# Two linear-attention blocks with batch normalization over eight 48 by 48 images

A Trainium2 kernel in raw Bass, and a series of changes to it. Each change is traced through the code, then its result is given.

The kernel runs three phases over eight images, with the order between engines set by explicit semaphores. In `phase_l0` the tensor engine forms keys, token-major values and queries, a context and the `x1` sums in PSUM. Operands are split into a float32r high half and a low remainder, and `product3` multiplies them in three matmuls. `phase_l1` walks six units of eight convolution groups per image, while masked products, denominators, normalization and outputs of the current and previous image are interleaved across the engines. `phase_out` folds the batch statistics into a scale and shift and adds the stored `x1`.

## The inputs

The reference program's inputs, by name, type and shape:

~~~text
x: float32 [8, 256, 48, 48]
L0_conv_Wk: float32 [256, 256]
L0_conv_bk: float32 [256]
L0_conv_Wq: float32 [256, 256]
L0_conv_bq: float32 [256]
L0_conv_Wv: float32 [256, 256]
L0_conv_bv: float32 [256]
L0_conv_Wp: float32 [256, 256]
L0_conv_bp: float32 [256]
L1_conv_w_qkv: float32 [768, 256]
L1_conv_w_dw: float32 [768, 1, 5, 5]
L1_conv_w_pw: float32 [96, 8, 8]
L1_conv_w_proj: float32 [256, 512]
L1_conv_bn_gamma: float32 [256]
L1_conv_bn_beta: float32 [256]
~~~

## The kernel

This version passes the check below. Parts that the changes do not touch are left out, as marked.

~~~python
from contextlib import ExitStack
import concourse.bass as bass
from concourse import mybir
from concourse.alu_op_type import AluOpType as ALU
ACT = mybir.ActivationFunctionType
F32 = mybir.dt.float32
F32R = mybir.dt.float32r
AX = mybir.AxisListType
P = 128
NIMG, C, H, W = 8, 256, 48, 48
HW = H * W
CT = C // P
CHUNK = 8 * W
NCH = HW // CHUNK
HEADS0, HD0 = 8, 32
PAIR = 2 * P
NPAIR = HW // PAIR
DIM, SCALE5 = 8, 5
NU = 6
PARTS = (1, 2, 1, 2, 0, 0)
HALVES = (0, 0, 1, 1, 0, 1)
EPS_ATT, EPS_BN = 1e-15, 1e-5
NG = 8
PY, PX = H // 2, W // 4
PLANE = PY * PX
ROW = PX + 1
PADDED = (PY + 1) * ROW
COLUMNS = (2, 3, 0, 1)
NB = 16
HB = NB // 2
KROWS = 3
OUTS = DIM * NG
WINDOW = PY * ROW
DT, AG = -(-NG * PADDED // P), HW // (2 * P)
DG = -(-DT // 2)
QPAD = DT * P
PRODUCTS = ((0, 0, 0), (0, 1, 0), (2, 0, 1), (2, 1, 1))
SEG = (0, None, DG, 2 * DG)
NTR = 2 * DG
SPIN = HW // 2
SPINS = [[lane // 16 * 16 + 2 * k + lane % 2 for lane in range(32)] for k in range(DIM)]
def slot_of(product):
    _, source, half = PRODUCTS[product]
    return 2 * source + half
def wait_count(eng, sem, value):
    if isinstance(value, int) and value <= 0:
        return
    eng.wait_ge(sem, value)
# ... lines 49 to 63 left out
def phase_l0(nc, dram, sem):
    with ExitStack() as ctx:
        def sb(name, shape, dtype=F32):
            return ctx.enter_context(nc.sbuf_tensor(name, shape, dtype))
        def ps(name, shape):
            return ctx.enter_context(nc.psum_tensor(name, shape, F32))
# ... lines 70 to 97 left out
        ep = ps("ep", [P, 2, 512])
        def ebank(n):
            return ep[:, n % 2, :].rearrange("p (t c) -> p t c", t=2)
        (w_in, wkqv_in, w_hi, w_lo, x_in0, x_in1, x_out0, x_out1, hi_ready, lo_ready, k_filled, k_freed, nmax_ready, exp_done,
         qv_filled, v_done, q_added, e_filled, e_freed, ctx_step, ctx_masked, rk_ready, m_filled, mthi_ready, mtlo_ready, qnlo_ready, q_maxed,
         q_shifted, q_exp, q_summed, q_recip, q_ready, x_filled, x1_done) = (
            sem(f"l0_{n}") for n in (
# ... lines 105 to 108 left out
        NW = 5
        NE = 2 * NPAIR
        NK = CT * NCH
        PIECES = 4
        PIECE = HW // PIECES
        x_first = [sem(f"l0_x_first{s}") for s in range(PIECES)]
        def piece(array, par, s):
            return array[:, par, :, s * PIECE:(s + 1) * PIECE]
        def split_input(eng, par, it):
            eng.wait_ge(x_in[1 - par], (it + 1) * 16)
            return 1 - par
        block = ctx.enter_context(nc.Block())
        @block.sync
        def _(sp):
            sp.dma_start(wkqv[:], dram["wkqv"]).then_inc(wkqv_in, 16)
            for s in range(PIECES):
                sp.dma_start(piece(xs, 0, s), dram["x"][0][:, :, s * PIECE:(s + 1) * PIECE]).then_inc(x_first[s], 16)
            for dst, name in ((wp, "wp"), (bqv, "bqv"), (bkp, "bkp"), (ident, "ident"), (mask32, "mask32")):
                sp.dma_start(dst[:], dram[name]).then_inc(w_in, 16)
            sp.dma_start(xs[:, 1], dram["x"][1]).then_inc(x_in[1], 16)
            for it in range(0, NIMG // 2 - 1):
                for par in range(2):
                    written = settle(sp, (2 * it + par + 1) * NPAIR)
                    stored = settle(sp, (it + 1) * 16)
                    here = settle(sp, 2 * it + par)
                    there = settle(sp, 2 * it + par + 2)
                    sp.wait_ge(x1_done, written)
                    sp.dma_start(image_of(dram["x1"], here),
                                 xs[:, par]).then_inc(x_out[par], 16)
                    sp.wait_ge(x_out[par], stored)
                    sp.dma_start(xs[:, par], image_of(dram["x"], there)).then_inc(x_in[par], 16)
            for par in range(2):
                n = NIMG - 2 + par
                sp.wait_ge(x1_done, (n + 1) * NPAIR)
                sp.dma_start(dram["x1"][n], xs[:, par]).then_inc(x_out[par], 16)
            for par in range(2):
                sp.wait_ge(x_out[par], 16 * NIMG // 2)
        @block.tensor
        def _(pe):
            pe.wait_ge(w_in, 16 * NW)
            pe.wait_ge(w_hi, 1)
            pe.wait_ge(w_lo, 1)
            def product3(out, left, right, start, stop):
                (lhi, llo), (rhi, rlo) = left, right
                nc.tensor.matmul(out, lhi, rhi, start=start, stop=False, skip_group_check=True)
                nc.tensor.matmul(out, lhi, rlo, start=False, stop=False, skip_group_check=True)
                return nc.tensor.matmul(out, llo, rhi, start=False, stop=stop, skip_group_check=True)
            def image(n, par):
                def x_part(kc, first, size):
                    return tuple(x[:, par, kc, first:first + size] for x in (xhi, xlo))
                def w_part(kc, first, size):
                    return tuple(w[:, kc, first:first + size] for w in (whi, wlo))
                def key_group(g):
                    m, c = g // NCH, g % NCH
                    if g < 2:
                        wait_count(pe, x1_done, n * NPAIR - 1 + g)
                    else:
                        pe.wait_ge(k_freed, n * NK + g - 1)
                    for kc in range(CT):
                        mm = product3(kx[:, (g + 1) % 2, :CHUNK], w_part(kc, m * P, P), x_part(kc, c * CHUNK, CHUNK),
                                      kc == 0, kc == CT - 1)
                    mm.then_inc(k_filled, 1)
                def token_major(g):
                    wait_count(pe, v_done, n * NPAIR + g - 1)
                    wait_count(pe, q_added, n * NPAIR + g - 1)
                    for t in range(2):
                        for kc in range(CT):
                            mm = product3(qv[:, 2 * (g % 2) + t, :], x_part(kc, (2 * g + t) * P, P),
                                          w_part(kc, C, 2 * C), kc == 0, kc == CT - 1)
                    mm.then_inc(qv_filled, 1)
                def turn_keys(g):
                    if g == 0:
# ... lines 181 to 184 left out
                    for t in range(2):
                        for h in range(CT):
                            mm = nc.tensor.transpose(ebank(g)[:, t, h * P:(h + 1) * P],
                                                     keys[:, h, (2 * g + t) * P:(2 * g + t + 1) * P], ident[:])
                    mm.then_inc(e_filled, 1)
                def context(g):
                    pe.wait_ge(e_freed, n * NE + g + 1)
# ... lines 192 to 194 left out
                    for t in range(2):
                        for h in range(CT):
                            mm = nc.tensor.matmul(kx[:, 0, h * P:(h + 1) * P],
# ... lines 198 to 200 left out
                                                  stop=(g == NPAIR - 1 and t == 1), skip_group_check=True)
                    mm.then_inc(ctx_step, 1)
                def turn_queries(g):
                    k = NPAIR + g
                    pe.wait_ge(q_ready, n * NPAIR + g + 1)
                    pe.wait_ge(e_freed, n * NE + k - 1)
                    if g >= 2:
                        pe.wait_ge(qnlo_ready, n * NPAIR + g - 1)
                    for t in range(2):
                        for h in range(CT):
                            src = qs[:, g, t, 4 * h:4 * h + 4, :].rearrange("p a b -> p (a b)")
                            mm = nc.tensor.transpose(ebank(k)[:, h, t * P:(t + 1) * P], src, ident[:])
                    mm.then_inc(e_filled, 1)
                def x1_group(g):
                    pe.wait_ge(e_freed, n * NE + NPAIR + g + 1)
                    pe.wait_ge(qnlo_ready, n * NPAIR + g + 1)
                    if g == 0:
                        pe.wait_ge(mthi_ready, (n + 1) * CT)
                        pe.wait_ge(mtlo_ready, (n + 1) * CT)
                    if g >= 2:
                        pe.wait_ge(x1_done, n * NPAIR + g - 1)
                    for m in range(CT):
                        for kc in range(CT):
                            mm = product3(kx[:, g % 2, m * PAIR:(m + 1) * PAIR],
                                          tuple(a[:, kc, m * P:(m + 1) * P] for a in (mthi, mtlo)),
                                          tuple(a[:, g % 2, kc, :] for a in (qnhi, qnlo)), kc == 0, kc == CT - 1)
                    mm.then_inc(x_filled, 1)
                pe.wait_ge(hi_ready, (n + 1) * PIECES)
                pe.wait_ge(lo_ready, (n + 1) * PIECES)
                for g in range(NK):
                    key_group(g)
                for g in range(NPAIR):
                    token_major(g)
                    if g >= 2:
                        turn_keys(g - 2)
# ... lines 236 to 242 left out
                turn_queries(1)
                pe.wait_ge(ctx_masked, n + 1)
                for h in range(CT):
                    mm = nc.tensor.matmul(kx[:, 1, h * C:(h + 1) * C], ctxm[:, h], wp[:, h],
                                          start=True, stop=True, skip_group_check=True)
                mm.then_inc(m_filled, 1)
                for g in range(NPAIR):
                    if 1 <= g < NPAIR - 1:
                        turn_queries(g + 1)
                    x1_group(g)
            for par in range(2):
                image(par, par)
# ... lines 255 to 258 left out
        def _(act):
            act.wait_ge(wkqv_in, 16)
            nc.scalar.copy(whi[:], wkqv[:]).then_inc(w_hi, 1)
            def high(par, s):
                nc.scalar.copy(piece(xhi, par, s), piece(xs, par, s)).then_inc(hi_ready, 1)
            for s in range(PIECES):
                act.wait_ge(x_first[s], 16)
                high(0, s)
            act.wait_ge(w_in, 16 * NW)
            def image(n, par, it, nxt):
                def exponentials(g):
                    act.wait_ge(e_filled, n * NE + g + 1)
                    wait_count(act, ctx_step, n * NPAIR + g - 1)
                    nc.scalar.copy(ekT[:, g % 2], ebank(g)).then_inc(e_freed, 1)
                def exp_q(g):
                    act.wait_ge(q_shifted, n * NPAIR + g + 1)
                    nc.scalar.activation(qs[:, g], qs[:, g], ACT.Exp).then_inc(q_exp, 1)
                wait_count(act, e_filled, n * NE)
                for g in range(NK):
                    m, c = g // NCH, g % NCH
                    act.wait_ge(k_filled, n * NK + g + 1)
                    nc.scalar.activation(keys[:, m, c * CHUNK:(c + 1) * CHUNK], kx[:, (g + 1) % 2, :CHUNK],
                                         ACT.Identity, bias=bkp[:, 0, m:m + 1]).then_inc(k_freed, 1)
                wait_count(act, rk_ready, n)
                for m in range(CT):
                    act.wait_ge(nmax_ready, n * CT + m + 1)
                    nc.scalar.activation(keys[:, m, :], keys[:, m, :], ACT.Exp, bias=nmax[:, m:m + 1],
                                         accum_out=ksum[:, m:m + 1]).then_inc(exp_done, 1)
                for g in range(NPAIR):
                    if g >= 2:
                        exponentials(g - 2)
                    exp_q(g)
                    if nxt and 5 <= g < 5 + PIECES:
                        if g == 5:
                            wait_count(act, qv_filled, n * NPAIR)
                        high(split_input(act, par, it), g - 5)
                for g in range(NPAIR - 2, NPAIR):
                    exponentials(g)
                def queries(g):
                    act.wait_ge(e_filled, n * NE + NPAIR + g + 1)
                    wait_count(act, x_filled, n * NPAIR + (g - 1 if g >= 2 else 0))
                    nc.scalar.copy(qnhi[:, g % 2], ebank(NPAIR + g)).then_inc(e_freed, 1)
                for g in range(2):
                    queries(g)
                act.wait_ge(m_filled, n + 1)
                act.wait_ge(rk_ready, n + 1)
                wait_count(act, mtlo_ready, n * CT)
                wait_count(act, x_filled, n * NPAIR)
                for h in range(CT):
                    nc.scalar.activation(mthi[:, h], kx[:, 1, h * C:(h + 1) * C], ACT.Copy, scale=rk[:, h:h + 1]
                                         ).then_inc(mthi_ready, 1)
                for g in range(2, NPAIR):
                    queries(g)
# ... lines 312 to 319 left out
        def _(pool):
            def low(n, par, s):
                pool.wait_ge(hi_ready, n * PIECES + s + 1)
                nc.gpsimd.tensor_tensor(piece(xlo, par, s), piece(xs, par, s), piece(xhi, par, s).bitcast(F32),
                                        ALU.subtract).then_inc(lo_ready, 1)
            for s in range(PIECES):
                low(0, 0, s)
            def image(n, par, nxt):
                for g in range(NPAIR):
                    pool.wait_ge(q_recip, n * NPAIR + g + 1)
                    qh = qs[:, g].rearrange("p t h d -> p (t h) d")
                    nc.gpsimd.tensor_tensor(qh, qh, qrc[:, g % 2].rearrange("p (h o) -> p h o", o=1).to_broadcast(
                        [P, 2 * HEADS0, HD0]), ALU.mult).then_inc(q_ready, 1)
                if nxt:
                    for s in range(PIECES):
                        low(n + 1, 1 - par, s)
            for par in range(2):
                image(par, par, True)
            for it in range(1, NIMG // 2 - 1):
                for par in range(2):
                    image(2 * it + par, par, True)
            for par in range(2):
                image(NIMG - 2 + par, par, par == 0)
        @block.vector
        def _(dve):
            dve.wait_ge(w_hi, 1)
            nc.vector.tensor_tensor(wlo[:], wkqv[:], whi[:].bitcast(F32), ALU.subtract).then_inc(w_lo, 1)
            dve.wait_ge(w_in, 16 * NW)
            def image(n, par):
                def values(g):
                    dve.wait_ge(qv_filled, n * NPAIR + g + 1)
# ... lines 351 to 354 left out
                def shift_q(g):
# ... lines 356 to 361 left out
                    dve.wait_ge(q_added, n * NPAIR + g + 1)
                    nc.vector.tensor_reduce(qmx[:, g % 2], qh, AX.X, ALU.max).then_inc(q_maxed, 1)
                    dve.wait_ge(q_maxed, n * NPAIR + g + 1)
                    nc.vector.tensor_tensor(qh, qh, qmx[:, g % 2].rearrange("p (h o) -> p h o", o=1).to_broadcast(
                        [P, 2 * HEADS0, HD0]), ALU.subtract).then_inc(q_shifted, 1)
                def sum_q(g):
                    qh = qs[:, g].rearrange("p t h d -> p (t h) d")
# ... lines 369 to 373 left out
                def low_q(g):
                    dve.wait_ge(e_freed, n * NE + NPAIR + g + 1)
                    wait_count(dve, x_filled, n * NPAIR + (g - 1 if g >= 2 else 0))
                    nc.vector.tensor_tensor(qnlo[:, g % 2], ebank(NPAIR + g), qnhi[:, g % 2].bitcast(F32),
                                            ALU.subtract).then_inc(qnlo_ready, 1)
# ... lines 379 to 387 left out
                for m in range(CT):
                    dve.wait_ge(k_freed, n * NK + (m + 1) * NCH)
                    nc.vector.tensor_reduce(nmax[:, m:m + 1], keys[:, m, :], AX.X, ALU.max,
                                            negate=True).then_inc(nmax_ready, 1)
                for g in range(NPAIR):
                    values(g)
# ... lines 394 to 397 left out
                dve.wait_ge(exp_done, (n + 1) * CT)
                wait_count(dve, mthi_ready, n * CT)
                wait_count(dve, mtlo_ready, n * CT)
                nc.vector.reciprocal(rk[:], ksum[:]).then_inc(rk_ready, 1)
                dve.wait_ge(ctx_step, (n + 1) * NPAIR)
                nc.vector.tensor_tensor(ctxm[:], kx[:, 0, 0:CT * P].rearrange("p (h k) -> p h k", h=CT),
                                        mask32[:].rearrange("p (o k) -> p o k", o=1).to_broadcast([P, CT, P]),
                                        ALU.mult).then_inc(ctx_masked, 1)
                low_q(0)
                low_q(1)
                dve.wait_ge(rk_ready, n + 1)
                dve.wait_ge(mthi_ready, (n + 1) * CT)
                for h in range(CT):
                    nc.vector.scalar_tensor_tensor(out=mtlo[:, h], in0=kx[:, 1, h * C:(h + 1) * C], scalar=rk[:, h:h + 1],
                                                   in1=mthi[:, h].bitcast(F32), op0=ALU.mult, op1=ALU.subtract
                                                   ).then_inc(mtlo_ready, 1)
                for g in range(NPAIR):
                    if 1 <= g < NPAIR - 1:
# ... lines 416 to 422 left out
def phase_l1(nc, dram, sem, bnst, q, x1, work, early):
    with ExitStack() as ctx:
        def sb(name, shape, dtype=F32):
            return ctx.enter_context(nc.sbuf_tensor(name, shape, dtype))
        def ps(name, shape):
            return ctx.enter_context(nc.psum_tensor(name, shape, F32))
# ... lines 429 to 465 left out
        NFIRST, NW = 1, 5
        last_image = NIMG - 1
        NDEN = NCH // 2
        NREP, NLAY = 16, 16
        Y_CHUNKS = {1: (0, 1), 2: (2, 3), 3: (4, 5)}
        SPREADS = {(0, 5): range(0, 2), (0, 6): range(2, 5), (0, 7): range(5, 8),
# ... lines 472 to 491 left out
        def shares(groups, first, last):
            return [range(groups * max(0, min(c, last) - first) // (last - first),
                          groups * max(0, min(c + 1, last) - first) // (last - first)) for c in range(NG)]
# ... lines 495 to 498 left out
        def _(sp):
# ... lines 500 to 518 left out
            def lay_store(i, u):
                for h in range(2):
                    sp.wait_ge(cv_freed, i * (NU * NG) + u * NG + 4 * (h + 1))
                    wait_count(sp, lay_done[u % 2][h], laid_at(i, u - 2))
                    sp.dma_start(dram["phases"][u % 2, 4 * h:4 * h + 4].rearrange("j p n -> p j n"), stage[:, h]
                                 ).then_inc(lay_stored[u % 2][h], 16)
            def lay_load(i, u):
                part, half = PARTS[u], HALVES[u]
                dst = kva[:, part - 1] if part else q[:, 2 + half]
                if part:
                    wait_count(sp, vkd_ready, 2 * i + (1 if u >= 2 else 0))
                else:
                    wait_count(sp, y_out, 16 * len(Y_CHUNKS) * i)
                    wait_count(sp, bn_done, 2 * NCH * i)
                for h in range(2):
                    sp.wait_ge(lay_stored[u % 2][h], laid_at(i, u))
                    sp.dma_start(dst[h:P:2], dram["phases"][u % 2, 4 * h:4 * h + 4].rearrange(
                        "j (k o) n -> (j k) (o n)", o=NG)).then_inc(lay_done[u % 2][h], 16)
            def image(i, nxt):
                for u in range(NU):
                    if u + 2 < NU or nxt:
                        ahead, v = unit_at(i, u + 2)
                        sp.wait_ge(wc_ready, 2 * (i * NU + u) + 2)
                        sp.dma_start(taps[:, v % 2], dram["taps"][v]).then_inc(taps_in[v % 2], 16)
                    lay_store(i, u)
                    if u == 3:
                        lay_load(i, 2)
                    if u != 2:
                        lay_load(i, u)
                    if u == 3 and nxt:
                        sp.wait_ge(pj_filled, i * (NU * NG) + NU * NG)
                        sp.dma_start(x1[:], dram["x1"][i + 1]).then_inc(x_in, 16)
                    if u + 2 < NU or nxt:
                        replicate(*unit_at(i, u + 2))
                    if u in Y_CHUNKS and i:
                        sp.wait_ge(y_freed, 2 * NCH * (i - 1) + 2 * (Y_CHUNKS[u][-1] + 1))
                        store_y(i - 1, Y_CHUNKS[u])
            def store_y(at, chunks):
# ... lines 557 to 562 left out
            sp.wait_ge(y_out, 16 * len(Y_CHUNKS) * (NIMG - 1))
            sp.wait_ge(cv_filled, NIMG * NU * NG)
            for u in (NU - 2, NU - 1):
                for h in range(2):
# ... lines 567 to 576 left out
        def _(pe):
# ... lines 578 to 605 left out
            def product(i, p, groups):
# ... lines 607 to 618 left out
                for g in groups:
# ... lines 620 to 626 left out
                    if g == 0:
                        wait_count(pe, y_freed, 2 * NCH * (i - 1) if p == 0 else 2 * NCH * i - (8 if p == 2 else 0))
                    for t in tiles_of(p, g):
                        for kv in range(2):
                            first = (2 * g + t) * P
                            src = (kva if source else qpad)[:, kv, first:first + P]
                            mm = nc.tensor.transpose(tr[:, g % 2, (2 * kv + t) * P:(2 * kv + t + 1) * P], src, ident[:])
                    mm.then_inc(tr_filled, 1)
                    if g >= 1:
                        step(g - 1)
                    if g == last:
                        step(g)
            def turn_product(i, p):
                pe.wait_ge(vkm_ready, 4 * i + p + 1)
                wait_count(pe, sb_freed, 4 * i + p)
                nc.tensor.transpose(ao[:, 0:P], vkm[:, p % 2, :], ident[:]).then_inc(sa_filled, 1)
            def project_product(i, p):
                pe.wait_ge(sa_freed, 4 * i + p + 1)
                wait_count(pe, sb_freed, 4 * i + p)
                nc.tensor.matmul(ao[:, P:P + C], vkmT[:, p % 2, :], wproj[:, slot_of(p), :],
                                 start=True, stop=True, skip_group_check=True).then_inc(sb_filled, 1)
            def denominators(i, d):
                if d == 0:
                    pe.wait_ge(sb_freed, 4 * i + 4)
                    pe.wait_ge(dsel_ready, 4 * i + 4)
                    pe.wait_ge(cv_freed, (i + 1) * NU * NG)
# ... lines 653 to 656 left out
                else:
                    pe.wait_ge(den_freed, i * NDEN + d)
                for e in range(2):
                    for j in range(4):
                        c = 2 * d + e
                        mm = nc.tensor.matmul(ao[32 * j:32 * j + 32, 0:CHUNK], dsel[:, j, e, :],
                                              q[:, j, c * CHUNK:(c + 1) * CHUNK], start=(e == 0), stop=(e == 1),
                                              skip_group_check=True)
                mm.then_inc(den_filled, 1)
            def spread_out(i, ks):
                for k in ks:
# ... lines 668 to 680 left out
                    nc.tensor.matmul(bc_bank(i, k)[:, :CHUNK], spread[:, c % 2, j, :], rlo[:, d % 2, :],
                                     start=False, stop=True).then_inc(bc_filled, 1)
            def output(i, chunks, u):
                pe.wait_ge(bc_freed, 4 * NCH * (i + 1))
                if u is not None:
                    pe.wait_ge(tr_freed, (i + 1) * NTR + (DG if u < 2 else 2 * DG))
                    pe.wait_ge(cv_freed, (i + 1) * (NU * NG) + (u + 1) * NG)
                for c in chunks:
                    for m in range(CT):
                        k = 2 * c + m
                        if c >= chunks[0] + 2:
                            pe.wait_ge(y_freed, 2 * NCH * i + k - 3)
                        for j in range(4):
                            mm = nc.tensor.matmul(y_bank(k)[:, :CHUNK], mt[:, j, m * P:(m + 1) * P],
                                                  q[:, j, c * CHUNK:(c + 1) * CHUNK], start=(j == 0), stop=(j == 3))
                        mm.then_inc(y_filled, 1)
            def image(i, prev, nxt):
                for u in range(NU):
                    if u == 0 and not prev:
                        product(i, 0, range(DG))
                    for j in range(NG):
                        convolve(i, u, j)
                        if u == 0 and prev:
                            if j == 4:
                                turn_product(i - 1, 3)
                            if j == 5:
                                project_product(i - 1, 3)
                            product(i, 0, shares(DG, 0, 8)[j])
                            if j >= 6:
# ... lines 710 to 754 left out
        def _(act):
# ... lines 756 to 803 left out
            def round_reciprocals(i, d):
                act.wait_ge(r_ready, i * NDEN + d + 1)
                wait_count(act, bc_filled, 4 * NCH * i + (8 if d == 2 else 0))
                nc.scalar.copy(rhi[:, d % 2, :], rcp[:, (d % 2) * CHUNK:(d % 2 + 1) * CHUNK]).then_inc(rhi_ready, 1)
            def turn_product(i, p):
                act.wait_ge(sa_filled, 4 * i + p + 1)
                nc.scalar.copy(vkmT[:, p % 2, :], ao[:, 0:P]).then_inc(sa_freed, 1)
            def project_product(i, p):
                act.wait_ge(sb_filled, 4 * i + p + 1)
                if not (isinstance(i, int) and i == 0):
                    act.wait_ge(y_filled, 2 * NCH * i)
                nc.scalar.copy(mt[:, slot_of(p), :], ao[:, P:P + C]).then_inc(sb_freed, 1)
            def output(i, chunks):
                for c in chunks:
                    for m in range(CT):
                        act.wait_ge(y_filled, 2 * NCH * i + 2 * c + 2)
                        nc.scalar.copy(q[:, 2 + m, c * CHUNK:(c + 1) * CHUNK], y_bank(2 * c + m)[:, :CHUNK]
                                       ).then_inc(y_freed, 1)
            def image(i, prev, nxt):
                for u in range(NU):
                    if u == 0 and not prev:
                        product(i, 0, range(DG))
                    for j in range(NG):
                        convolve(i, u, j)
                        if u == 0 and prev:
                            if j == 4:
                                turn_product(i - 1, 3)
                            if j == 5:
                                project_product(i - 1, 3)
                            product(i, 0, shares(DG, 0, 8)[j])
                        if u == 1 and j == 0 and prev:
                            round_reciprocals(i - 1, 2)
                        if u == 2:
                            product(i, 2, shares(DG, 0, 8)[j])
                        if u == 5 and i == last_image:
                            product(i, 3, shares(AG, 0, 8)[j])
                        if u == 4 and j == 0:
                            turn_product(i, 1)
                        if u == 4 and j == 2:
                            project_product(i, 1)
                        if u == 4 and j == 4:
                            turn_product(i, 2)
                        if u == 4 and j == 6:
                            project_product(i, 2)
                    for c in range(NG):
                        if u + 2 < NU or nxt:
                            project(*unit_at(i, u + 2), [c])
                        if u == 0 and prev and c in (0, 3):
                            round_reciprocals(i - 1, c // 3)
                    if u in Y_CHUNKS and prev:
                        output(i - 1, Y_CHUNKS[u])
                    if u == 1:
                        turn_product(i, 0)
                    if u == 3:
                        project_product(i, 0)
                        copy_queries(i, 4)
                    if u == 4:
                        copy_queries(i, 5)
# ... lines 862 to 875 left out
        def _(pool):
            nc.gpsimd.memset(rep[:, :, NB * PADDED:], 0.0)
            nc.gpsimd.memset(qpad[:], 0.0).then_inc(zeroed, 1)
            nc.gpsimd.memset(kvT[:, :, 1, :, P:P + 1], 1.0).then_inc(ones_set, 1)
            pool.wait_ge(w_in, 16 * NW)
            def masked(i, p):
                source = PRODUCTS[p][1]
                spread_in = source == 1 and not (i == last_image and p == 3)
                if not spread_in:
                    pool.wait_ge(vk_freed, 2 * i + (p + 1) // 2 + 1)
                    whole, total = vkraw[:, raw_slot(p), 0:P], vkraw[:, raw_slot(p), P:P + 1]
                else:
                    pool.wait_ge(vkd_ready, 2 * i + p // 2 + 1)
                    whole = vkd[:, p // 2, 0:DIM].rearrange("p (x c h) -> p x c h", x=1, h=1).to_broadcast([P, NG, DIM, 2])
                    total = vkd[:, p // 2, DIM:DIM + 1]
                shape = (lambda a: a.rearrange("p (x c h) -> p x c h", x=NG, c=DIM)) if spread_in else (lambda a: a)
                wait_count(pool, sa_filled, 4 * i + p - 1)
                nc.gpsimd.tensor_tensor(shape(vkm[:, p % 2, :]), shape(mask8[:, source]), whole, ALU.mult).then_inc(vkm_ready, 1)
                wait_count(pool, den_filled, NDEN * i)
                nc.gpsimd.tensor_tensor(dsel[:, slot_of(p)].rearrange("p e h -> p (e h)"),
                                        headsel[:, source].rearrange("p e h -> p (e h)"),
                                        total.to_broadcast([P, 64]), ALU.mult).then_inc(dsel_ready, 1)
            def attend(i):
                for d in range(NDEN):
                    pool.wait_ge(rhi_ready, i * NDEN + d + 1)
                    wait_count(pool, bc_filled, 4 * NCH * i + (8 if d == 2 else 0))
                    nc.gpsimd.tensor_tensor(rlo[:, d % 2, :], rcp[:, (d % 2) * CHUNK:(d % 2 + 1) * CHUNK],
                                            rhi[:, d % 2, :].bitcast(F32), ALU.subtract).then_inc(rlo_ready, 1)
            for i in range(NIMG):
                if i:
                    masked(i - 1, 3)
                    attend(i - 1)
                for p in range(3):
                    masked(i, p)
            masked(last_image, 3)
            attend(last_image)
        @block.vector
        def _(dve):
            def weights(i, u, halves=range(2)):
                for h in halves:
                    blocks = slice(HB * h, HB * h + HB)
                    if h == 0:
                        dve.wait_ge(taps_in[u % 2], 16 * (NU // 2 * i + u // 2 + 1))
                    wait_count(dve, cv_filled, i * (NU * NG) + (u - 1) * NG + 4 * (h + 1))
                    for dy in range(KROWS):
                        op = nc.vector.tensor_tensor(
                            wc[:, blocks, dy],
                            taps[:, u % 2, blocks, 0:DIM].rearrange("p g (c o) -> p g c o", o=1).to_broadcast([P, HB, DIM, NG]),
                            taps[:, u % 2, blocks, DIM + dy * NG:DIM + (dy + 1) * NG].rearrange("p g (c o) -> p g c o", c=1).to_broadcast([P, HB, DIM, NG]),
                            ALU.mult)
                    op.then_inc(wc_ready, 1)
            def spin(i, p, share):
                first = (2 * i + p // 2) * 16
                kc, vc = kva[:, 0], kva[:, 1]
                if share[0] == 0:
                    for u in (PRODUCTS[p][0], PRODUCTS[p][0] + 1):
                        for h in range(2):
                            dve.wait_ge(lay_done[u % 2][h], laid_at(i, u))
                def turn(t):
                    piece = slice(t // DIM * SPIN, (t // DIM + 1) * SPIN)
                    wait_count(dve, spun_summed, first + t - 1)
                    nc.vector.stream_shuffle(spun[:, t % 2], vc[:, piece], SPINS[t % DIM]).then_inc(spun_ready, 1)
                def add(t):
                    piece = slice(t // DIM * SPIN, (t // DIM + 1) * SPIN)
                    out = (sums[:, 0] if t < DIM else sums[:, 1])[:, t % DIM:t % DIM + 1]
                    dve.wait_ge(spun_ready, first + t + 1)
                    nc.vector.scalar_tensor_tensor(out=spun[:, t % 2], in0=kc[:, piece], scalar=1.0, in1=spun[:, t % 2],
                                                   op0=ALU.mult, op1=ALU.mult, accum_out=out).then_inc(spun_summed, 1)
                for t in share:
                    if t == 0:
                        turn(0)
                    if t + 1 < 16:
                        turn(t + 1)
                    add(t)
                if share[-1] == 15:
                    wait_count(dve, dsel_ready, 4 * (i - 1) + p + 1)
                    nc.vector.tensor_reduce(vkd[:, p // 2, DIM:DIM + 1], kc, AX.X, ALU.add)
                    dve.wait_ge(spun_summed, first + 16)
                    nc.vector.tensor_tensor(vkd[:, p // 2, 0:DIM], sums[:, 0], sums[:, 1], ALU.add).then_inc(vkd_ready, 1)
            def reciprocals(i, d):
                dve.wait_ge(den_filled, i * NDEN + d + 1)
                wait_count(dve, rlo_ready, i * NDEN + (1 if d == 2 else 0))
                r = rcp[:, (d % 2) * CHUNK:(d % 2 + 1) * CHUNK]
                nc.vector.tensor_scalar(r, ao[:, 0:CHUNK], EPS_ATT, None, ALU.add).then_inc(den_freed, 1)
                dve.wait_ge(den_freed, i * NDEN + d + 1)
                nc.vector.reciprocal(r, r).then_inc(r_ready, 1)
            def normalize(i, ks):
                for k in ks:
                    c, j = k // 4, k % 4
                    dve.wait_ge(bc_filled, 4 * NCH * i + k + 1)
                    qc = q[:, j, c * CHUNK:(c + 1) * CHUNK]
                    nc.vector.tensor_tensor(qc, qc, bc_bank(i, k)[:, :CHUNK], ALU.mult).then_inc(bc_freed, 1)
            def statistics(i, chunks):
                for c in chunks:
                    for m in range(CT):
                        dve.wait_ge(y_freed, 2 * NCH * i + 2 * c + m + 1)
                        nc.vector.bn_stats(bnst_at(i, m, c), q[:, 2 + m, c * CHUNK:(c + 1) * CHUNK]).then_inc(bn_done, 1)
            def bnst_at(i, m, c):
                if isinstance(i, int):
                    return bnst[:, m, i, c, :]
                return bnst[:, m, bass.ds(i, 1), c, :].rearrange("p o s -> p (o s)")
            def image(i, prev):
                if not prev:
                    weights(i, 0)
                weights(i, 1, [0])
                if prev:
                    for d in range(NDEN):
                        reciprocals(i - 1, d)
                    normalize(i - 1, range(12))
                weights(i, 1, [1])
                if prev:
                    normalize(i - 1, range(12, 4 * NCH))
                weights(i, 2)
                spin(i, 1, range(0, 6))
                if prev:
                    statistics(i - 1, Y_CHUNKS[1])
                spin(i, 1, range(6, 10))
                weights(i, 3)
                spin(i, 1, range(10, 16))
                if prev:
                    statistics(i - 1, Y_CHUNKS[2])
                weights(i, 4)
                if i != last_image:
                    spin(i, 3, range(0, 9))
                if prev:
                    statistics(i - 1, Y_CHUNKS[3])
                weights(i, 5)
                if i != last_image:
                    spin(i, 3, range(9, 14))
                    weights(i + 1, 0)
                    spin(i, 3, range(14, 16))
            image(0, False)
            for i in range(1, NIMG):
                image(i, True)
# ... lines 1010 to 1015 left out
def phase_out(nc, dram, sem, bnst, q, x1, early):
    with ExitStack() as ctx:
        def sb(name, shape):
            return ctx.enter_context(nc.sbuf_tensor(name, shape, F32))
# ... lines 1020 to 1034 left out
        NB = len(buffers)
# ... lines 1036 to 1038 left out
        def _(sp):
            sp.dma_start(gb[:], dram["gb"]).then_inc(g_in, 16)
            for k in range(len(early), NIMG):
                y, x, loaded = buffers[k % NB]
                if k >= NB:
                    sp.wait_ge(store[k % NB], 16 * (k // NB))
                if k > len(early):
                    sp.dma_start(y, dram["y"][order[k]]).then_inc(loaded, 16)
                sp.dma_start(x, dram["x1"][order[k]]).then_inc(loaded, 16)
        @block.gpsimd
        def _(pool):
            for k in range(NIMG):
                pool.wait_ge(summed, k + 1)
                pool.dma_start(dram["out"][order[k]], buffers[k % NB][0]).then_inc(store[k % NB], 16)
            for r in range(NB):
                pool.wait_ge(store[r], 16 * len(range(r, NIMG, NB)))
        @block.scalar
        def _(act):
            act.wait_ge(stat, CT + 1)
            nc.scalar.activation(rt[:], ve[:], ACT.Sqrt).then_inc(root, 1)
            act.wait_ge(stat, CT + 9)
            for k in range(NIMG):
                y, _, loaded = buffers[k % NB]
                if k:
                    act.wait_ge(loaded, 32 * (k // NB + (1 if k % NB else 0)))
                for m in range(CT):
                    last = nc.scalar.activation(y[:, m], y[:, m], ACT.Identity, bias=sh[:, m:m + 1], scale=sc[:, m:m + 1])
                last.then_inc(scaled, 1)
        @block.vector
        def _(dve):
            done = [0]
            def step(op):
                done[0] += 1
                op.then_inc(stat, 1)
                dve.wait_ge(stat, done[0])
            for m in range(CT):
                step(nc.vector.bn_aggr(agg[:, m], bnst[:, m].rearrange("p i c s -> p (i c s)")))
            step(nc.vector.tensor_scalar(ve[:], agg[:, :, 1], EPS_BN, None, ALU.add))
            dve.wait_ge(root, 1)
            dve.wait_ge(g_in, 16)
            step(nc.vector.reciprocal(r0[:], rt[:]))
            step(nc.vector.tensor_tensor(t0[:], r0[:], r0[:], ALU.mult))
            step(nc.vector.tensor_tensor(t0[:], t0[:], ve[:], ALU.mult))
            step(nc.vector.tensor_scalar(t0[:], t0[:], -0.5, 1.5, ALU.mult, ALU.add))
            step(nc.vector.tensor_tensor(r0[:], r0[:], t0[:], ALU.mult))
            step(nc.vector.tensor_tensor(sc[:], r0[:], gb[:, 0], ALU.mult))
            step(nc.vector.tensor_tensor(t0[:], agg[:, :, 0], sc[:], ALU.mult))
            nc.vector.tensor_tensor(sh[:], gb[:, 1], t0[:], ALU.subtract).then_inc(stat, 1)
            for k in range(NIMG):
                y, x, _ = buffers[k % NB]
                dve.wait_ge(scaled, k + 1)
                nc.vector.tensor_tensor(y, y, x, ALU.add).then_inc(summed, 1)
def build(nc, dram):
    with ExitStack() as ctx:
        def sem(name):
            return ctx.enter_context(nc.semaphore(name))
        bnst = ctx.enter_context(nc.sbuf_tensor("bnst", [P, CT, NIMG, NCH, 6], F32))
        phase_l0(nc, dram, sem)
        q = ctx.enter_context(nc.sbuf_tensor("q", [P, 4, HW], F32))
        x1 = ctx.enter_context(nc.sbuf_tensor("x1", [P, CT, HW], F32))
        work = ctx.enter_context(nc.sbuf_tensor("work", [P, 5 * CT * HW + 2 * CHUNK], F32))
# ... lines 1100 to 1151 left out
def kernel(**inputs):
# ... lines 1153 to 1157 left out
    for name, a in layouts(inputs).items():
        arrays[f"in_{name}"] = a
        dram[name] = nc.dram_tensor(f"in_{name}", a.shape, mybir.dt.from_np(a.dtype), kind="ExternalInput").ap()
    for name in ("x1", "y"):
        dram[name] = nc.dram_tensor(f"scratch_{name}", (NIMG, P, CT, HW), F32).ap()
    dram["padded"] = nc.dram_tensor("scratch_padded", (2, NG, P, PADDED), F32).ap()
    dram["phases"] = nc.dram_tensor("scratch_phases", (2, NG, P, PLANE), F32).ap()
    dram["out"] = nc.dram_tensor("out_0", (NIMG, P, CT, HW), F32, kind="ExternalOutput").ap()
# ... lines 1166 to 1171 left out
~~~

## The check

Each version is built for the chip and then run in the instruction-level simulator with its race detector on. The run must end, and the outputs must be finite and agree with the reference within bounds. A version can fail by a data race (a PSUM bank conflict among them), a semaphore race, a deadlock, NaN or inf, wrong values, a read of memory that it has not written, or a refusal by the build. The simulator fills memory that was never written with NaN and refuses most reads of bytes that still belong to an earlier tile.

## Change 1, to the kernel above

~~~diff
--- before.py
+++ after.py
@@ -98,6 +98,8 @@
         ep = ps("ep", [P, 2, 512])
         def ebank(n):
             return ep[:, n % 2, :].rearrange("p (t c) -> p t c", t=2)
+        def mbank(h):
+            return kx[:, 1, 0:C] if h == 0 else qv[:, 2, 0:C]
         (w_in, wkqv_in, w_hi, w_lo, x_in0, x_in1, x_out0, x_out1, hi_ready, lo_ready, k_filled, k_freed, nmax_ready, exp_done,
          qv_filled, v_done, q_added, e_filled, e_freed, ctx_step, ctx_masked, rk_ready, m_filled, mthi_ready, mtlo_ready, qnlo_ready, q_maxed,
          q_shifted, q_exp, q_summed, q_recip, q_ready, x_filled, x1_done) = (
@@ -145,7 +147,6 @@
                 sp.wait_ge(x_out[par], 16 * NIMG // 2)
         @block.tensor
         def _(pe):
-            pe.wait_ge(w_in, 16 * NW)
             pe.wait_ge(w_hi, 1)
             pe.wait_ge(w_lo, 1)
             def product3(out, left, right, start, stop):
@@ -305,7 +306,7 @@
                 wait_count(act, mtlo_ready, n * CT)
                 wait_count(act, x_filled, n * NPAIR)
                 for h in range(CT):
-                    nc.scalar.activation(mthi[:, h], kx[:, 1, h * C:(h + 1) * C], ACT.Copy, scale=rk[:, h:h + 1]
+                    nc.scalar.activation(mthi[:, h], mbank(h), ACT.Copy, scale=rk[:, h:h + 1]
                                          ).then_inc(mthi_ready, 1)
                 for g in range(2, NPAIR):
                     queries(g)
@@ -322,8 +323,6 @@
                 pool.wait_ge(hi_ready, n * PIECES + s + 1)
                 nc.gpsimd.tensor_tensor(piece(xlo, par, s), piece(xs, par, s), piece(xhi, par, s).bitcast(F32),
                                         ALU.subtract).then_inc(lo_ready, 1)
-            for s in range(PIECES):
-                low(0, 0, s)
             def image(n, par, nxt):
                 for g in range(NPAIR):
                     pool.wait_ge(q_recip, n * NPAIR + g + 1)
@@ -344,6 +343,10 @@
         def _(dve):
             dve.wait_ge(w_hi, 1)
             nc.vector.tensor_tensor(wlo[:], wkqv[:], whi[:].bitcast(F32), ALU.subtract).then_inc(w_lo, 1)
+            for s in range(PIECES):
+                dve.wait_ge(hi_ready, s + 1)
+                nc.vector.tensor_tensor(piece(xlo, 0, s), piece(xs, 0, s), piece(xhi, 0, s).bitcast(F32),
+                                        ALU.subtract).then_inc(lo_ready, 1)
             dve.wait_ge(w_in, 16 * NW)
             def image(n, par):
                 def values(g):
~~~

The change defines mbank, points the scalar engine's mthi reads at it, removes the tensor engine's opening w_in wait, and moves the first image's xlo split from gpsimd to vector. Two things are to be checked: whether every tensor-engine read of ident and wp still follows the w_in loads, and whether mbank(h) names, for each h, the PSUM region that the matmul before m_filled writes.

The tensor engine first reads `ident` in `turn_keys(0)`, after all 12 key groups, and `wp` later still. `key_group(2)` waits for `k_freed` >= 1, and the scalar engine raises `k_freed` only behind its own `act.wait_ge(w_in, 16 * NW)`. All five loads are therefore in before either array is read. The moved split waits for `hi_ready` s + 1 per piece and still raises `lo_ready` four times.

The matmuls write `kx[:, 1, h * C:(h + 1) * C]`. `mbank(0)` is that region, but `mbank(1)` is `qv[:, 2, 0:C]`, last filled by `token_major(7)`. The `m_filled` wait puts the read after that write and, as tensor waits for `ctx_masked` first, after vector's `values` loop, and `x1_group(0)` waits for `mthi_ready` before the next image rewrites the slot.

So `mthi[:, 1]` holds foreign but finite numbers. Vector still sets `mtlo` to `kx` times `rk` minus `mthi`, so the two halves sum to the right matrix up to rounding. `product3` omits only `mtlo` times `qnlo`, and `qnlo` is the float32r remainder of the query. The loss is of rounding size.

Verdict: it passes the check.

Result: the version passed the check.

## Change 2, to the kernel above

~~~diff
--- before.py
+++ after.py
@@ -895,35 +895,48 @@
                 nc.gpsimd.tensor_tensor(dsel[:, slot_of(p)].rearrange("p e h -> p (e h)"),
                                         headsel[:, source].rearrange("p e h -> p (e h)"),
                                         total.to_broadcast([P, 64]), ALU.mult).then_inc(dsel_ready, 1)
-            def attend(i):
-                for d in range(NDEN):
-                    pool.wait_ge(rhi_ready, i * NDEN + d + 1)
-                    wait_count(pool, bc_filled, 4 * NCH * i + (8 if d == 2 else 0))
-                    nc.gpsimd.tensor_tensor(rlo[:, d % 2, :], rcp[:, (d % 2) * CHUNK:(d % 2 + 1) * CHUNK],
-                                            rhi[:, d % 2, :].bitcast(F32), ALU.subtract).then_inc(rlo_ready, 1)
-            for i in range(NIMG):
-                if i:
-                    masked(i - 1, 3)
-                    attend(i - 1)
-                for p in range(3):
-                    masked(i, p)
-            masked(last_image, 3)
-            attend(last_image)
-        @block.vector
-        def _(dve):
             def weights(i, u, halves=range(2)):
                 for h in halves:
                     blocks = slice(HB * h, HB * h + HB)
                     if h == 0:
-                        dve.wait_ge(taps_in[u % 2], 16 * (NU // 2 * i + u // 2 + 1))
-                    wait_count(dve, cv_filled, i * (NU * NG) + (u - 1) * NG + 4 * (h + 1))
+                        pool.wait_ge(taps_in[u % 2], 16 * (NU // 2 * i + u // 2 + 1))
+                    wait_count(pool, cv_filled, i * (NU * NG) + (u - 1) * NG + 4 * (h + 1))
                     for dy in range(KROWS):
-                        op = nc.vector.tensor_tensor(
+                        op = nc.gpsimd.tensor_tensor(
                             wc[:, blocks, dy],
                             taps[:, u % 2, blocks, 0:DIM].rearrange("p g (c o) -> p g c o", o=1).to_broadcast([P, HB, DIM, NG]),
                             taps[:, u % 2, blocks, DIM + dy * NG:DIM + (dy + 1) * NG].rearrange("p g (c o) -> p g c o", c=1).to_broadcast([P, HB, DIM, NG]),
                             ALU.mult)
                     op.then_inc(wc_ready, 1)
+            def attend(i, ds):
+                for d in ds:
+                    pool.wait_ge(rhi_ready, i * NDEN + d + 1)
+                    wait_count(pool, bc_filled, 4 * NCH * i + (8 if d == 2 else 0))
+                    nc.gpsimd.tensor_tensor(rlo[:, d % 2, :], rcp[:, (d % 2) * CHUNK:(d % 2 + 1) * CHUNK],
+                                            rhi[:, d % 2, :].bitcast(F32), ALU.subtract).then_inc(rlo_ready, 1)
+            weights(0, 0)
+            for i in range(NIMG):
+                if i:
+                    masked(i - 1, 3)
+                weights(i, 1, [0])
+                if i:
+                    attend(i - 1, [0])
+                weights(i, 1, [1])
+                if i:
+                    attend(i - 1, [1, 2])
+                weights(i, 2)
+                masked(i, 0)
+                weights(i, 3)
+                masked(i, 1)
+                weights(i, 4)
+                masked(i, 2)
+                weights(i, 5)
+                if i != last_image:
+                    weights(i + 1, 0)
+            masked(last_image, 3)
+            attend(last_image, range(NDEN))
+        @block.vector
+        def _(dve):
             def spin(i, p, share):
                 first = (2 * i + p // 2) * 16
                 kc, vc = kva[:, 0], kva[:, 1]
@@ -975,35 +988,25 @@
                     return bnst[:, m, i, c, :]
                 return bnst[:, m, bass.ds(i, 1), c, :].rearrange("p o s -> p (o s)")
             def image(i, prev):
-                if not prev:
-                    weights(i, 0)
-                weights(i, 1, [0])
                 if prev:
                     for d in range(NDEN):
                         reciprocals(i - 1, d)
                     normalize(i - 1, range(12))
-                weights(i, 1, [1])
                 if prev:
                     normalize(i - 1, range(12, 4 * NCH))
-                weights(i, 2)
                 spin(i, 1, range(0, 6))
                 if prev:
                     statistics(i - 1, Y_CHUNKS[1])
                 spin(i, 1, range(6, 10))
-                weights(i, 3)
                 spin(i, 1, range(10, 16))
                 if prev:
                     statistics(i - 1, Y_CHUNKS[2])
-                weights(i, 4)
                 if i != last_image:
                     spin(i, 3, range(0, 9))
                 if prev:
                     statistics(i - 1, Y_CHUNKS[3])
-                weights(i, 5)
                 if i != last_image:
-                    spin(i, 3, range(9, 14))
-                    weights(i + 1, 0)
-                    spin(i, 3, range(14, 16))
+                    spin(i, 3, range(9, 16))
             image(0, False)
             for i in range(1, NIMG):
                 image(i, True)
~~~

The change moves weights from the vector engine to gpsimd, interleaving it there with masked and an attend split by d. Two things are to be checked: whether every wait in the new gpsimd order can be met without work that depends on a later gpsimd instruction, and whether spin, normalize and statistics stay correctly ordered without the cv_filled and taps_in waits that weights made on vector.

On gpsimd, `weights(i, 1, [0])` and `[1]` wait for `cv_filled` 48i + 4 and 48i + 8, both from unit 0. Between them `attend(i - 1, [0])` needs the `rhi_ready` that scalar raises at u == 0, c == 0, which uses no unit 1 weights. The d = 2 copy on scalar follows `convolve(i, 1, 0)`, and both unit 1 halves are issued by then. `masked(i, 0)` follows `cv_filled` 48i + 16, and scalar takes `turn_product(i, 0)` only after its eight `convolve(i, 1, j)`. `masked(i, 1)` needs `spin(i, 1)`, which waits for the loads of units 0 and 1; `masked(i - 1, 3)` needs units 2 and 3 of the earlier image. Their weights all stand earlier in the queue, so every wait looks backward.

On vector, `spin` opens with `lay_done` waits for both units and turns its buffers on `spun_ready` and `spun_summed`. `lay_load` overwrites `kva` only after `vkd_ready`. `normalize` waits for `bc_filled` per bank and `statistics` for `y_freed` per chunk. The removed waits guarded `wc` and `taps`, and they moved to gpsimd with those accesses.

Verdict: it passes the check.

Result: the version passed the check.

## Change 3, to the kernel above

~~~diff
--- before.py
+++ after.py
@@ -541,15 +541,16 @@
                         sp.wait_ge(wc_ready, 2 * (i * NU + u) + 2)
                         sp.dma_start(taps[:, v % 2], dram["taps"][v]).then_inc(taps_in[v % 2], 16)
                     lay_store(i, u)
-                    if u == 3:
-                        lay_load(i, 2)
-                    if u != 2:
+                    if u not in (2, 3):
                         lay_load(i, u)
                     if u == 3 and nxt:
                         sp.wait_ge(pj_filled, i * (NU * NG) + NU * NG)
                         sp.dma_start(x1[:], dram["x1"][i + 1]).then_inc(x_in, 16)
                     if u + 2 < NU or nxt:
                         replicate(*unit_at(i, u + 2))
+                    if u == 3:
+                        lay_load(i, 2)
+                        lay_load(i, 3)
                     if u in Y_CHUNKS and i:
                         sp.wait_ge(y_freed, 2 * NCH * (i - 1) + 2 * (Y_CHUNKS[u][-1] + 1))
                         store_y(i - 1, Y_CHUNKS[u])
@@ -638,10 +639,13 @@
                         step(g)
             def turn_product(i, p):
                 pe.wait_ge(vkm_ready, 4 * i + p + 1)
-                wait_count(pe, sb_freed, 4 * i + p)
+                if p == 1:
+                    pe.wait_ge(sa_freed, 4 * i + p)
+                else:
+                    wait_count(pe, sb_freed, 4 * i + p)
                 nc.tensor.transpose(ao[:, 0:P], vkm[:, p % 2, :], ident[:]).then_inc(sa_filled, 1)
             def project_product(i, p):
-                pe.wait_ge(sa_freed, 4 * i + p + 1)
+                pe.wait_ge(sa_freed, 4 * i + max(p + 1, 2))
                 wait_count(pe, sb_freed, 4 * i + p)
                 nc.tensor.matmul(ao[:, P:P + C], vkmT[:, p % 2, :], wproj[:, slot_of(p), :],
                                  start=True, stop=True, skip_group_check=True).then_inc(sb_filled, 1)
@@ -701,9 +705,9 @@
                     for j in range(NG):
                         convolve(i, u, j)
                         if u == 0 and prev:
-                            if j == 4:
+                            if j == 0:
                                 turn_product(i - 1, 3)
-                            if j == 5:
+                            if j == 2:
                                 project_product(i - 1, 3)
                             product(i, 0, shares(DG, 0, 8)[j])
                             if j >= 6:
@@ -826,9 +830,9 @@
                     for j in range(NG):
                         convolve(i, u, j)
                         if u == 0 and prev:
-                            if j == 4:
+                            if j == 0:
                                 turn_product(i - 1, 3)
-                            if j == 5:
+                            if j == 2:
                                 project_product(i - 1, 3)
                             product(i, 0, shares(DG, 0, 8)[j])
                         if u == 1 and j == 0 and prev:
@@ -975,8 +979,7 @@
                     return bnst[:, m, i, c, :]
                 return bnst[:, m, bass.ds(i, 1), c, :].rearrange("p o s -> p (o s)")
             def image(i, prev):
-                if not prev:
-                    weights(i, 0)
+                weights(i, 0)
                 weights(i, 1, [0])
                 if prev:
                     for d in range(NDEN):
@@ -986,24 +989,21 @@
                 if prev:
                     normalize(i - 1, range(12, 4 * NCH))
                 weights(i, 2)
-                spin(i, 1, range(0, 6))
                 if prev:
                     statistics(i - 1, Y_CHUNKS[1])
-                spin(i, 1, range(6, 10))
+                spin(i, 1, range(0, 6))
                 weights(i, 3)
-                spin(i, 1, range(10, 16))
                 if prev:
                     statistics(i - 1, Y_CHUNKS[2])
+                spin(i, 1, range(6, 16))
                 weights(i, 4)
-                if i != last_image:
-                    spin(i, 3, range(0, 9))
                 if prev:
                     statistics(i - 1, Y_CHUNKS[3])
+                if i != last_image:
+                    spin(i, 3, range(0, 8))
                 weights(i, 5)
                 if i != last_image:
-                    spin(i, 3, range(9, 14))
-                    weights(i + 1, 0)
-                    spin(i, 3, range(14, 16))
+                    spin(i, 3, range(8, 16))
             image(0, False)
             for i in range(1, NIMG):
                 image(i, True)
~~~

The change reorders lay_load, weights, spin and statistics, moves the previous image's last turn_product and project_product earlier, and alters their semaphore waits. Two things are to be checked: whether the sa_freed count that project_product awaits for p = 0 can be reached before its matmul issues, and whether sync can reach lay_load of units 2 and 3 without awaiting work held behind spin(i, 3).

For p = 0 the line `pe.wait_ge(sa_freed, 4 * i + max(p + 1, 2))` asks for 4i + 2. `sa_freed` rises once per scalar `turn_product`. The copy for p = 0, at the end of u == 1, brings it to 4i + 1; the copy for p = 1 stands at u == 4, j == 0. Between them, at the end of u == 3, scalar meets `project_product(i, 0)`, which waits for `sb_filled` 4i + 1.

Only the project matmuls raise `sb_filled`, and those with p >= 1 wait for `sb_freed` 4i + p, which needs that same scalar step. The Trainium skill's PSUM page makes the scalar queue strict FIFO. In image 0, tensor's p = 0 matmul needs `sa_freed` 2, the second copy sits behind `sb_filled` 1, and `sb_filled` 1 needs the matmul. The circle closes wherever tensor issues the p = 1 transpose.

On sync, `lay_load` of units 2 and 3 waits for `vkd_ready` 2i + 1. `spin(i, 1)` raises it, and vector issues that ahead of `spin(i, 3)`. That place holds, yet image 0 cannot finish.

Verdict: it deadlocks.

Result: the version deadlocked.

~~~text
DeadlockException: Deadlock detected!
simulate(): machine quiescent with 26 timeline(s) still parked — deadlock:
  core 0 I-15157: parked on SemWait { wait: SyncWait { sync_type: semaphore, id: 176, ant_name: Some("l1_sb_filled"), wait_mode: sem_ge_imm, wait_value: Some(1), wait_reg: None }, receive_overhead_ns: 8 }
  core 0 I-15159: parked on DeviceAcquire { device: Engine { engine: Activation, component: WAIT_STAGE }, role: OTHER, parts: DeviceParts { mask: 65535, mode: 0 } }
  core 0 I-15160: parked on DeviceAcquire { device: Engine { engine: Activation, component: WAIT_STAGE }, role: OTHER, parts: DeviceParts { mask: 65535, mode: 0 } }
  core 0 I-15161: parked on DeviceAcquire { device: Engine { engine: Activation, component: WAIT_STAGE }, role: OTHER, parts: DeviceParts { mask: 65535, mode: 0 } }
[cut]
~~~

## Change 4, on top of change 2

~~~diff
--- before.py
+++ after.py
@@ -145,7 +145,6 @@
                 sp.wait_ge(x_out[par], 16 * NIMG // 2)
         @block.tensor
         def _(pe):
-            pe.wait_ge(w_in, 16 * NW)
             pe.wait_ge(w_hi, 1)
             pe.wait_ge(w_lo, 1)
             def product3(out, left, right, start, stop):
@@ -160,6 +159,10 @@
                     return tuple(w[:, kc, first:first + size] for w in (whi, wlo))
                 def key_group(g):
                     m, c = g // NCH, g % NCH
+                    if n == 0 and m == 0:
+                        pieces = -(-(c + 1) * CHUNK // PIECE)
+                        pe.wait_ge(hi_ready, pieces)
+                        pe.wait_ge(lo_ready, pieces)
                     if g < 2:
                         wait_count(pe, x1_done, n * NPAIR - 1 + g)
                     else:
@@ -214,21 +217,24 @@
                 def x1_group(g):
                     pe.wait_ge(e_freed, n * NE + NPAIR + g + 1)
                     pe.wait_ge(qnlo_ready, n * NPAIR + g + 1)
-                    if g == 0:
-                        pe.wait_ge(mthi_ready, (n + 1) * CT)
-                        pe.wait_ge(mtlo_ready, (n + 1) * CT)
                     if g >= 2:
                         pe.wait_ge(x1_done, n * NPAIR + g - 1)
-                    for m in range(CT):
-                        for kc in range(CT):
+                    for kc in range(CT):
+                        if g == 0:
+                            pe.wait_ge(mthi_ready, n * CT + kc + 1)
+                            pe.wait_ge(mtlo_ready, n * CT + kc + 1)
+                        for m in range(CT):
                             mm = product3(kx[:, g % 2, m * PAIR:(m + 1) * PAIR],
                                           tuple(a[:, kc, m * P:(m + 1) * P] for a in (mthi, mtlo)),
                                           tuple(a[:, g % 2, kc, :] for a in (qnhi, qnlo)), kc == 0, kc == CT - 1)
                     mm.then_inc(x_filled, 1)
-                pe.wait_ge(hi_ready, (n + 1) * PIECES)
-                pe.wait_ge(lo_ready, (n + 1) * PIECES)
+                if n:
+                    pe.wait_ge(hi_ready, (n + 1) * PIECES)
+                    pe.wait_ge(lo_ready, (n + 1) * PIECES)
                 for g in range(NK):
                     key_group(g)
+                if n == 0:
+                    pe.wait_ge(w_in, 16 * NW)
                 for g in range(NPAIR):
                     token_major(g)
                     if g >= 2:
@@ -247,8 +253,8 @@
                                           start=True, stop=True, skip_group_check=True)
                 mm.then_inc(m_filled, 1)
                 for g in range(NPAIR):
-                    if 1 <= g < NPAIR - 1:
-                        turn_queries(g + 1)
+                    if g < NPAIR - 2:
+                        turn_queries(g + 2)
                     x1_group(g)
             for par in range(2):
                 image(par, par)
@@ -288,10 +294,10 @@
                     if g >= 2:
                         exponentials(g - 2)
                     exp_q(g)
-                    if nxt and 5 <= g < 5 + PIECES:
-                        if g == 5:
+                    if nxt and 3 <= g < 3 + PIECES:
+                        if g == 3:
                             wait_count(act, qv_filled, n * NPAIR)
-                        high(split_input(act, par, it), g - 5)
+                        high(split_input(act, par, it), g - 3)
                 for g in range(NPAIR - 2, NPAIR):
                     exponentials(g)
                 def queries(g):
@@ -322,8 +328,6 @@
                 pool.wait_ge(hi_ready, n * PIECES + s + 1)
                 nc.gpsimd.tensor_tensor(piece(xlo, par, s), piece(xs, par, s), piece(xhi, par, s).bitcast(F32),
                                         ALU.subtract).then_inc(lo_ready, 1)
-            for s in range(PIECES):
-                low(0, 0, s)
             def image(n, par, nxt):
                 for g in range(NPAIR):
                     pool.wait_ge(q_recip, n * NPAIR + g + 1)
@@ -344,6 +348,10 @@
         def _(dve):
             dve.wait_ge(w_hi, 1)
             nc.vector.tensor_tensor(wlo[:], wkqv[:], whi[:].bitcast(F32), ALU.subtract).then_inc(w_lo, 1)
+            for s in range(PIECES):
+                dve.wait_ge(hi_ready, s + 1)
+                nc.vector.tensor_tensor(piece(xlo, 0, s), piece(xs, 0, s), piece(xhi, 0, s).bitcast(F32),
+                                        ALU.subtract).then_inc(lo_ready, 1)
             dve.wait_ge(w_in, 16 * NW)
             def image(n, par):
                 def values(g):
@@ -406,8 +414,8 @@
                 low_q(0)
                 low_q(1)
                 dve.wait_ge(rk_ready, n + 1)
-                dve.wait_ge(mthi_ready, (n + 1) * CT)
                 for h in range(CT):
+                    dve.wait_ge(mthi_ready, n * CT + h + 1)
                     nc.vector.scalar_tensor_tensor(out=mtlo[:, h], in0=kx[:, 1, h * C:(h + 1) * C], scalar=rk[:, h:h + 1],
                                                    in1=mthi[:, h].bitcast(F32), op0=ALU.mult, op1=ALU.subtract
                                                    ).then_inc(mtlo_ready, 1)
~~~

The change narrows several startup and mthi/mtlo waits, moves the first xlo split to vector, issues turn_queries and high earlier, and makes kc the outer loop of x1_group. Two things are to be checked: whether both m sums in a kx bank keep their kc = 0 partials under the start flags, and whether scalar and vector never access bank kx[:, 1] at once.

In `x1_group` both sums lie in one 2 KiB bank: m picks columns 0 to 255 or 256 to 511 of `kx[:, g % 2]`. With kc outside, the products run (kc 0, m 0), (0, 1), (1, 0), (1, 1), and `kc == 0` starts both of the first two. By the Trainium skill's PSUM page, a start clears the written-bits of the whole bank. The second start clears m = 0's bits, so at kc = 1 its first matmul overwrites and the kc = 0 partial is lost.

That fault comes second, because `x1_group(0)` first waits for `mtlo_ready` n * CT + 1. Scalar issues its two `mthi` activations with no wait between them, reading columns 0 to 255 and then 256 to 511 of `kx[:, 1]`. Vector's h = 0 wait, `mthi_ready` n * CT + 1, is met by the first alone.

Vector then reads `kx[:, 1, 0:C]` while scalar may still read the other half on the same 128 partitions. The same page counts two reads as a collision whatever their columns. Nothing orders them, so the race precedes any `x1_group` matmul.

Verdict: it fails with a data race.

Result: the version failed with a data race.

~~~text
PsumBankConflict: PSUM bank conflict (core 0): DVE READ(kx) and the earlier Activation READ(kx) both use PSUM bank 1, partitions 0-31, and nothing orders them: the earlier instruction is Activation instruction #45 and engine DVE is only synchronized with Activation instructions through #44. Two engines may not access one 2048-byte PSUM bank within the same 32-partition quadrant at the same time, reads included and whether or not their bytes overlap (here partitions 0-127 on Activation and 0-127 on DVE): the bank is one single-ported RAM per partition and the hardware does not arbitrate. On trn2 the NEFF runs to completion and NRT reports TRAINIUM_NC_ERROR_TYPE_PSUM_COLLISION (NRT_EXEC_COMPLETED_WITH_ERR, code 1004), a colliding read can return corrupted data and a colliding Activation or DVE write is mostly dropped; measured for every pairing of a PE write, an Activation read or write and a DVE read or write in one block, clean across quadrants and across banks. Order the two with a semaphore wait, or put them on different banks. (neuron-cc's scheduler fences such pairs, in a pass concourse does not run; Tile serializes the accesses to each PSUM bank.)
[cut]
~~~

## Change 5, on top of change 2

~~~diff
--- before.py
+++ after.py
@@ -98,6 +98,8 @@
         ep = ps("ep", [P, 2, 512])
         def ebank(n):
             return ep[:, n % 2, :].rearrange("p (t c) -> p t c", t=2)
+        def mbank(h):
+            return kx[:, 1, 0:C] if h == 0 else qv[:, 2, 0:C]
         (w_in, wkqv_in, w_hi, w_lo, x_in0, x_in1, x_out0, x_out1, hi_ready, lo_ready, k_filled, k_freed, nmax_ready, exp_done,
          qv_filled, v_done, q_added, e_filled, e_freed, ctx_step, ctx_masked, rk_ready, m_filled, mthi_ready, mtlo_ready, qnlo_ready, q_maxed,
          q_shifted, q_exp, q_summed, q_recip, q_ready, x_filled, x1_done) = (
@@ -145,7 +147,6 @@
                 sp.wait_ge(x_out[par], 16 * NIMG // 2)
         @block.tensor
         def _(pe):
-            pe.wait_ge(w_in, 16 * NW)
             pe.wait_ge(w_hi, 1)
             pe.wait_ge(w_lo, 1)
             def product3(out, left, right, start, stop):
@@ -160,6 +161,10 @@
                     return tuple(w[:, kc, first:first + size] for w in (whi, wlo))
                 def key_group(g):
                     m, c = g // NCH, g % NCH
+                    if n == 0 and m == 0:
+                        pieces = -(-(c + 1) * CHUNK // PIECE)
+                        pe.wait_ge(hi_ready, pieces)
+                        pe.wait_ge(lo_ready, pieces)
                     if g < 2:
                         wait_count(pe, x1_done, n * NPAIR - 1 + g)
                     else:
@@ -171,6 +176,8 @@
                 def token_major(g):
                     wait_count(pe, v_done, n * NPAIR + g - 1)
                     wait_count(pe, q_added, n * NPAIR + g - 1)
+                    if g == 1:
+                        wait_count(pe, mtlo_ready, n * CT)
                     for t in range(2):
                         for kc in range(CT):
                             mm = product3(qv[:, 2 * (g % 2) + t, :], x_part(kc, (2 * g + t) * P, P),
@@ -214,21 +221,25 @@
                 def x1_group(g):
                     pe.wait_ge(e_freed, n * NE + NPAIR + g + 1)
                     pe.wait_ge(qnlo_ready, n * NPAIR + g + 1)
-                    if g == 0:
-                        pe.wait_ge(mthi_ready, (n + 1) * CT)
-                        pe.wait_ge(mtlo_ready, (n + 1) * CT)
                     if g >= 2:
                         pe.wait_ge(x1_done, n * NPAIR + g - 1)
-                    for m in range(CT):
-                        for kc in range(CT):
+                    for kc in range(CT):
+                        if g == 0:
+                            pe.wait_ge(mthi_ready, n * CT + kc + 1)
+                            pe.wait_ge(mtlo_ready, n * CT + kc + 1)
+                        for m in range(CT):
                             mm = product3(kx[:, g % 2, m * PAIR:(m + 1) * PAIR],
                                           tuple(a[:, kc, m * P:(m + 1) * P] for a in (mthi, mtlo)),
-                                          tuple(a[:, g % 2, kc, :] for a in (qnhi, qnlo)), kc == 0, kc == CT - 1)
+                                          tuple(a[:, g % 2, kc, :] for a in (qnhi, qnlo)), kc == 0 and m == 0,
+                                          kc == CT - 1)
                     mm.then_inc(x_filled, 1)
-                pe.wait_ge(hi_ready, (n + 1) * PIECES)
-                pe.wait_ge(lo_ready, (n + 1) * PIECES)
+                if n:
+                    pe.wait_ge(hi_ready, (n + 1) * PIECES)
+                    pe.wait_ge(lo_ready, (n + 1) * PIECES)
                 for g in range(NK):
                     key_group(g)
+                if n == 0:
+                    pe.wait_ge(w_in, 16 * NW)
                 for g in range(NPAIR):
                     token_major(g)
                     if g >= 2:
@@ -243,12 +254,11 @@
                 turn_queries(1)
                 pe.wait_ge(ctx_masked, n + 1)
                 for h in range(CT):
-                    mm = nc.tensor.matmul(kx[:, 1, h * C:(h + 1) * C], ctxm[:, h], wp[:, h],
-                                          start=True, stop=True, skip_group_check=True)
-                mm.then_inc(m_filled, 1)
+                    nc.tensor.matmul(mbank(h), ctxm[:, h], wp[:, h],
+                                     start=True, stop=True, skip_group_check=True).then_inc(m_filled, 1)
                 for g in range(NPAIR):
-                    if 1 <= g < NPAIR - 1:
-                        turn_queries(g + 1)
+                    if g < NPAIR - 2:
+                        turn_queries(g + 2)
                     x1_group(g)
             for par in range(2):
                 image(par, par)
@@ -288,10 +298,10 @@
                     if g >= 2:
                         exponentials(g - 2)
                     exp_q(g)
-                    if nxt and 5 <= g < 5 + PIECES:
-                        if g == 5:
+                    if nxt and 3 <= g < 3 + PIECES:
+                        if g == 3:
                             wait_count(act, qv_filled, n * NPAIR)
-                        high(split_input(act, par, it), g - 5)
+                        high(split_input(act, par, it), g - 3)
                 for g in range(NPAIR - 2, NPAIR):
                     exponentials(g)
                 def queries(g):
@@ -300,7 +310,6 @@
                     nc.scalar.copy(qnhi[:, g % 2], ebank(NPAIR + g)).then_inc(e_freed, 1)
                 for g in range(2):
                     queries(g)
-                act.wait_ge(m_filled, n + 1)
                 act.wait_ge(rk_ready, n + 1)
                 wait_count(act, mtlo_ready, n * CT)
                 wait_count(act, x_filled, n * NPAIR)
@@ -406,9 +415,9 @@
                 low_q(0)
                 low_q(1)
                 dve.wait_ge(rk_ready, n + 1)
-                dve.wait_ge(mthi_ready, (n + 1) * CT)
                 for h in range(CT):
-                    nc.vector.scalar_tensor_tensor(out=mtlo[:, h], in0=kx[:, 1, h * C:(h + 1) * C], scalar=rk[:, h:h + 1],
+                    dve.wait_ge(mthi_ready, n * CT + h + 1)
+                    nc.vector.scalar_tensor_tensor(out=mtlo[:, h], in0=mbank(h), scalar=rk[:, h:h + 1],
                                                    in1=mthi[:, h].bitcast(F32), op0=ALU.mult, op1=ALU.subtract
                                                    ).then_inc(mtlo_ready, 1)
                 for g in range(NPAIR):
~~~

The change narrows startup waits, issues turn_queries and high earlier, reorders x1_group with a new start condition, and puts the two ctxm products in mbank(h). Two things are to be checked: whether the scalar engine's mthi activation reads the region each product wrote, after it is written, and whether the m = 1 sum in x1_group begins from cleared has_written bits without its own start.

The products write `mbank(h)`: `kx[:, 1, 0:C]`, then `qv[:, 2, 0:C]`. Scalar still reads `kx[:, 1, h * C:(h + 1) * C]`, so for h = 1 it names the wrong region, and `key_group` fills only 384 of that bank's 512 columns. With the `m_filled` wait gone, image 0's `mthi` reads follow `rk_ready` 1 and `queries(1)`. Vector raises `rk_ready` before `ctx_masked`, and tensor issues `turn_queries(1)` before it waits for `ctx_masked`.

Scalar can thus read bank `kx[:, 1]` before or during tensor's write of it, and ahead of that write tensor waits on no count raised by those reads. The Trainium skill's PSUM page makes such an overlap a collision even at disjoint columns. Vector's narrowed wait would also let its h = 0 read meet scalar's h = 1 read, but vector has `low_q(0)` and `low_q(1)` to do first, while tensor's write needs `ctx_masked` alone.

In `x1_group`, the one start at kc = 0, m = 0 clears the bank's bits, so m = 1 overwrites first and then accumulates. That place holds; the race on `kx` precedes it.

Verdict: it fails with a data race.

Result: the version failed with a data race.

~~~text
PsumBankConflict: PSUM bank conflict (core 0): PE WRITE(kx) and the earlier Activation READ(kx) both use PSUM bank 1, partitions 0-31, and nothing orders them: the earlier instruction is Activation instruction #45 and engine PE is only synchronized with Activation instructions through #41. Two engines may not access one 2048-byte PSUM bank within the same 32-partition quadrant at the same time, reads included and whether or not their bytes overlap (here partitions 0-127 on Activation and 0-127 on PE): the bank is one single-ported RAM per partition and the hardware does not arbitrate. On trn2 the NEFF runs to completion and NRT reports TRAINIUM_NC_ERROR_TYPE_PSUM_COLLISION (NRT_EXEC_COMPLETED_WITH_ERR, code 1004), a colliding read can return corrupted data and a colliding Activation or DVE write is mostly dropped; measured for every pairing of a PE write, an Activation read or write and a DVE read or write in one block, clean across quadrants and across banks. Order the two with a semaphore wait, or put them on different banks. (neuron-cc's scheduler fences such pairs, in a pass concourse does not run; Tile serializes the accesses to each PSUM bank.)
[cut]
~~~
